# A change to a kernel

A Trainium2 kernel in raw Bass. Each change is traced through the code before it is run; then its result is given, and at the end why.

## The inputs

From the reference program:

~~~python
kernel_name = 'mk_cond_resid_d4_seqx_r4_aca9e0'
~~~

The reference program's inputs, by name, type and shape:

~~~text
x: float32 [64, 64, 512]
itok_B_1_198: int32 [64]
itok_B_0_7: int32 [64]
fside_8xS_0: float32 [8, 64]
L0_cond_weights: float32 [200, 64, 64]
L1_cond_weights: float32 [8, 64, 64]
L2_cond_weights: float32 [8, 64, 64]
L3_cond_Wg: float32 [512, 2048]
L3_cond_Wu: float32 [512, 2048]
L3_cond_Wd: float32 [2048, 512]
L3_cond_Ag: float32 [8, 512, 16]
L3_cond_Bg: float32 [8, 16, 2048]
L3_cond_Au: float32 [8, 512, 16]
L3_cond_Bu: float32 [8, 16, 2048]
L3_cond_Ad: float32 [8, 2048, 16]
L3_cond_Bd: float32 [8, 16, 512]
~~~

## The kernel

This version passes the check below. Parts that the changes do not touch are left out, as marked.

~~~python
from contextlib import ExitStack
import concourse.bass as bass
from concourse import mybir
F32 = mybir.dt.float32
F32R = mybir.dt.float32r
I32 = mybir.dt.int32
U32 = mybir.dt.uint32
ALU = mybir.AluOpType
ACT = mybir.ActivationFunctionType
P = 128
SAMPLES, C, T = 64, 64, 512
ADAPTERS, RANK = 8, 16
HIDDEN = 2048
KC = T // P
BLOCKS = HIDDEN // P
PAIRS = SAMPLES // 2
QUARTERS = 4
QP = PAIRS // QUARTERS
TP = QP // 2
TOK = TP * P
SUPER = BLOCKS // 2
UNITS = BLOCKS + 1
A11, S1, A12, S2, A22_T3, S3, A22 = range(7)
S4 = A22_T3
KH = 2 * TOK
# ... lines 26 to 35 stand in the diff
BDN_AT = 14
# ... lines 37 to 42 stand in the diff
            return ctx.enter_context(nc.sbuf_tensor(name, shape, dt))
        def bank(name):
            return ctx.enter_context(nc.psum_tensor(name, [P, 512], F32))
        def sem(name):
            return ctx.enter_context(nc.semaphore(name))
        xo_hi = sb("xo_hi", [P, 7, KH], F32R)
        xo_lo = sb("xo_lo", [P, 7, KH], F32R)
        acc = sb("acc", [P, 2, QP, T])
# ... lines 51 to 61 stand in the diff
        up0 = sb("up0", [P, TOK])
        up1 = sb("up1", [P, TOK])
        h_hi = sb("h_hi", [P, 2, 2, TOK], F32R)
        h_lo = sb("h_lo", [P, 2, 2, TOK], F32R)
        st_hi = sb("st_hi", [P, 4, WH])
        st_lo = sb("st_lo", [P, 7, WH])
# ... lines 68 to 91 left out
        px = bank("px")
        py = bank("py")
# ... lines 94 to 99 stand in the diff
            return ap.bitcast(F32)
        def part(ap):
            return ap.bitcast(F32R)
# ... lines 103 to 117 left out
        a2_raw = [acc[:, 1, i:i + 2, :].rearrange("p a n -> p (a n)") for i in (0, 6)]
        s_raw = {S1: acc[:, 1, 2:4, :].rearrange("p a n -> p (a n)"), S2: acc[:, 1, 4:6, :].rearrange("p a n -> p (a n)"),
                 S3: vacc[:, :, :].rearrange("p a n -> p (a n)"),
                 S4: wd_raw[:, :, :].rearrange("p a n -> p (a n)")[:, 0:KH]}
        layer_banks = pd + [px, py, pv, pz]
        turn_banks = [py, pv, py, pv]
# ... lines 124 to 131 stand in the diff
        consts = sem("consts")
        pool_step = sem("pool_step")
# ... lines 134 to 144 left out
        pick_made = sem("pick_made")
# ... lines 146 to 156 left out
        o_a2_kept = sem("o_a2_kept")
        o_s1_sum = sem("o_s1_sum")
# ... lines 159 to 166 stand in the diff
        turn_kept = sem("turn_kept")
        s1_summed = sem("s1_summed")
        s2_summed = sem("s2_summed")
        turn_summed = sem("turn_summed")
        turn_hi = sem("turn_hi")
        turn_lo_v = sem("turn_lo_v")
        turn_lo_p = sem("turn_lo_p")
# ... lines 174 to 179 left out
        layer_add = sem("layer_add")
        raw_in = sem("raw_in")
# ... lines 182 to 187 stand in the diff
        b_got_in = [sem(f"b_got_in{t}") for t in range(2)]
        p1_mm = sem("p1_mm")
        p5_mm = sem("p5_mm")
        p6_mm = sem("p6_mm")
        p2_mm = sem("p2_mm")
        p7_mm = sem("p7_mm")
        p3_mm = sem("p3_mm")
        lora22_mm = sem("lora22_mm")
        p4_mm = sem("p4_mm")
        s1_kept = sem("s1_kept")
        s5_kept = sem("s5_kept")
        s2_kept = sem("s2_kept")
        c11_done = sem("c11_done")
        u3_done = sem("u3_done")
        c12_done = sem("c12_done")
        c22_done = sem("c22_done")
        c21_kept = sem("c21_kept")
        silu0_done = sem("silu0_done")
        h_done = [sem(f"h_done{t}") for t in range(2)]
        h_hi_done = [sem(f"h_hi_done{t}") for t in range(2)]
        h_lo_done = [sem(f"h_lo_done{t}") for t in range(2)]
        down_half = sem("down_half")
        down_mm = sem("down_mm")
        down_add = sem("down_add")
        ua_hi_done = sem("ua_hi_done")
        ua_done = sem("ua_done")
# ... lines 214 to 224 left out
        def phase(q, m, t):
            return q * 2 * SUPER + 2 * m + t
        def blocks_done(q, b):
            return q * BLOCKS + b + 1
# ... lines 229 to 254 left out
        def parts_at(q, b):
            return turn_at(q, b - 1)
        def turns(q, j):
            return TP * q + j + 1
        def piece_at(q, b):
            return b + 2 if q == 0 and b + 2 < PIECES else None
        def piece(k):
            if k == 0:
                return slice(0, 4), slice(0, 2 * BW)
# ... lines 264 to 270 stand in the diff
            return [v[:, 0, :], v[:, 1, :]]
        def st_hi_of(lo):
            if lo == 0:
                return part(st_hi[:, :, :])
            return v[:, :, :].rearrange("p a n -> p (a n)")[:, 0:3 * WH].rearrange("p (k n) -> p k n", k=3)
        @block.sync
        def _(sp):
            def load_x(q, t):
                src = x[16 * q + 8 * t:16 * q + 8 * t + 8].rearrange("(q s) c t -> (s c) q t", s=2)
# ... lines 280 to 284 left out
            def next_weights(n):
                for g in range(4):
                    sp.wait_ge(w_done[g], n + 2)
                load_weights(n + 2)
# ... lines 289 to 302 stand in the diff
                sp.wait_ge(b_lo_done, k + 1)
                for g, st in enumerate((st_hi, st_lo)):
# ... lines 305 to 311 stand in the diff
                    sp.dma_start(xops[g, lo:hi, :, first:first + P].rearrange("k p n -> p k n"),
                                 st[:, :, c * P:(c + 1) * P]).then_inc(xops_out[lo // 4], 16)
            def store_last_pairs():
                q = QUARTERS - 1
                for p in range(TP, QP):
                    first = 2 * (QP * q + p)
# ... lines 318 to 320 left out
            def store_y(q, t):
                first = 16 * q + 8 * t
# ... lines 323 to 325 left out
            sp.dma_start(ints[:, 0, :], subject.partition_broadcast(P)).then_inc(ints_in, 16)
            sp.dma_start(w2_four, w2_rows.rearrange("p (j n) -> p j n", j=TP)).then_inc(e0_in, 16)
            sp.dma_start(w1_four, w1_pairs.rearrange("p (j n) -> p j n", j=TP)).then_inc(e0_in, 16)
# ... lines 329 to 339 stand in the diff
            for g in range(4):
                sp.wait_ge(w_done[g], 1)
# ... lines 342 to 348 stand in the diff
                n = unit(q, b)
                if b == 0 and q:
# ... lines 351 to 356 stand in the diff
                        load_b(k + 1)
                    store_b(k)
                if b == 2 and q + 1 < QUARTERS:
                    sp.wait_ge(p2_mm, n + 1)
# ... lines 361 to 364 left out
                if parts_at(q, b) is not None:
                    j = parts_at(q, b)
                    for done, (lo, hi) in ((turn_lo_v, (0, 4)), (turn_lo_p, (4, 7))):
                        sp.wait_ge(turn_hi, 2 * turns(q, j) - (hi == 4))
                        store_parts(0, j, lo, hi, st_hi_of(lo).bitcast(F32))
                        sp.wait_ge(done, turns(q, j))
                        store_parts(1, j, lo, hi, st_lo[:, lo:hi, :])
                if (q, b) == (0, BDN_AT - 1):
# ... lines 373 to 381 stand in the diff
                    for done, k in ((p1_mm, A11), (p5_mm, S1), (p6_mm, S2), (p2_mm, A12), (p7_mm, S3), (p3_mm, S4),
                                    (p4_mm, A22)):
# ... lines 384 to 401 stand in the diff
            chain = [0]
# ... lines 403 to 441 left out
            def down_low(n):
                gp.wait_ge(dn_hi_done, n + 1)
                low(wd_lo[:, n % 2, :], wd_raw[:, n % 2, :], wd_hi[:, n % 2, :]).then_inc(dn_done, 1)
            def h_low(q, b, t):
                gp.wait_ge(h_hi_done[t], blocks_done(q, b))
                low(h_lo[:, t, b % 2, :], (g1 if t else g0)[:, :], h_hi[:, t, b % 2, :]).then_inc(h_lo_done[t], 1)
            for q, b in units():
# ... lines 449 to 451 left out
                if (q, b) == (0, BDN_AT):
                    gp.wait_ge(bdn_hi_done, 1)
                    low(bdn_lo[:, :], st_lo[:, 0:2, :].rearrange("p k n -> p (k n)"), bdn_hi[:, :]
# ... lines 455 to 485 stand in the diff
            def copy(dst, src):
                return act.activation(dst, src, ACT.Copy)
# ... lines 488 to 501 stand in the diff
            act.dma_start(ints[:, 1, :], adapter.partition_broadcast(P)).then_inc(ints_in, 16)
# ... lines 503 to 523 left out
            def keep_s1(n):
                act.wait_ge(p1_mm, n + 1)
                copy(g0[:, :], px[:, :]).then_inc(s1_kept, 1)
            def keep_s5(n):
                act.wait_ge(p5_mm, n + 1)
                copy(up1[:, :], py[:, :]).then_inc(s5_kept, 1)
# ... lines 530 to 545 stand in the diff
                    act.wait_ge(bdown_mm, q * QP + TP * t)
                copy(v_parts(q, t)[0], vacc[:, t, :]).then_inc(v_hi_done, 1)
            def ua_high(q, t, m):
                src = ((g0, up0), (g1, up1))[t][m]
                if q:
                    act.wait_ge(down_mm, 5 * (phase(q - 1, SUPER - 1, t) + 1))
                if (t, m) == (0, 0):
                    act.wait_ge(c11_done, unit(q, -1) + 1)
                elif (t, m) == (0, 1):
                    act.wait_ge(c12_done, unit(q, -1) + 1)
                elif (t, m) == (1, 0):
                    act.wait_ge(c21_kept, unit(q, -1) + 1)
# ... lines 558 to 600 stand in the diff
                    act.wait_ge(turn_mm, turns(q, j))
                    if turns(q, j) > 1:
# ... lines 603 to 610 stand in the diff
                if piece_at(q, b) is not None:
                    b_high(piece_at(q, b))
                if (q, b) == (0, BDN_AT):
                    act.wait_ge(bdn_in, 16)
                    copy(bdn_hi[:, :], st_lo[:, 0:2, :].rearrange("p k n -> p (k n)")).then_inc(bdn_hi_done, 1)
                j = parts_at(q, b)
                if j is not None:
                    act.wait_ge(turn_summed, turns(q, j))
# ... lines 619 to 625 stand in the diff
                    act.activation(g0[:, :], g0[:, :], ACT.Silu).then_inc(silu0_done, 1)
                else:
                    ua_high(q, 0, 0)
                i = pair_at(q, b)
                if i is not None:
                    pair = PAIR_ORDER[i]
# ... lines 632 to 638 stand in the diff
                    if b < 2:
                        act.wait_ge(sel_mm, q * QP + TP)
                    else:
                        act.wait_ge(down_mm, 5 * (phase(q, b // 2 - 1, 0) + 1))
# ... lines 643 to 647 left out
                if b >= 0:
                    if b == 0:
                        act.wait_ge(ua_done, 4 * q + 4)
                    else:
                        act.wait_ge(h_lo_done[1], blocks_done(q, b - 1))
                    act.activation(g1[:, :], px[:, :], ACT.Silu).then_inc(c21_kept, 1)
                else:
# ... lines 655 to 661 stand in the diff
                    if b < 2:
                        act.wait_ge(sel_mm, (q + 1) * QP)
                    elif b % 2 == 0:
                        act.wait_ge(down_half, phase(q, b // 2 - 1, 1) + 1)
# ... lines 666 to 675 left out
        def _(dve):
# ... lines 677 to 717 left out
            def tables():
                link(dve.memset(pattern[:, :, :], 0.0))
                for part in range(2):
                    for term in (part, part + 2):
                        dve.tensor_scalar(pattern[:, part, term * RANK:(term + 1) * RANK], r_int2[:, :],
# ... lines 723 to 737 stand in the diff
                dve.tensor_tensor(to(3), raw_w(1), to(1), ALU.subtract).then_inc(t_done, 1)
            def weights_low(n, g):
                lo, hi = GROUPS[g]
                src = w_raw[:, :, g, :] if g < 3 else w_raw[:, 1:2, 3, :]
                dve.wait_ge(w_hi_done[g], n + 1)
                dve.tensor_tensor(wg_lo[:, lo:hi, :], src, wg_hi[:, lo:hi, :], ALU.subtract).then_inc(w_done[g], 1)
# ... lines 744 to 748 left out
            def o_combine(t):
                dve.wait_ge(of_mm, t + 1)
                dve.tensor_tensor(f_four[t], four((pv, py)[t][:, :]), eb_four[t], ALU.add).then_inc(of_add, 1)
# ... lines 752 to 759 stand in the diff
                for j in range(TP):
                    p = q * QP + TP * t + j
                    if p >= TP:
                        dve.wait_ge(sel_mm, p - TP + 1)
                    dve.tensor_tensor(
                        sel[:, j],
                        pattern[:, :, :].unsqueeze(2).to_broadcast([P, 2, 2, 4 * RANK]),
                        onehot[:, 2 * p:2 * p + 2].unsqueeze(1).unsqueeze(3).to_broadcast([P, 2, 2, 4 * RANK]),
                        ALU.mult).then_inc(sel_done, 1)
# ... lines 769 to 807 left out
            for j in range(TP):
                dve.wait_ge(o_a1_hi, j + 1)
                ins = dve.tensor_tensor(
                    xo_lo[:, A11:A12 + 1:2, :].rearrange("p k (c n) -> p k c n", c=2)[:, :, :, j * P:(j + 1) * P],
                    pd[j][:, :].rearrange("p (k c n) -> p k c n", k=2, c=2),
# ... lines 813 to 820 stand in the diff
            dve.wait_ge(o_s1_sum, 2)
            for j in range(TP):
                dve.tensor_tensor(of_pair(s_raw[S2], j), of_pair(s_raw[S1], j), chunks(pd[j][:, 0:WH]), ALU.subtract
                                  ).then_inc(o_s2_sum, 1)
            o_low(S1, s_raw[S1])
            dve.wait_ge(e_out, 2 * 16)
            for j in range(TP):
                dve.tensor_tensor(of_pair(s_raw[S3], j), chunks(pd[j][:, 0:WH]), of_pair(a2_raw[0], j), ALU.subtract
                                  ).then_inc(o_s3_sum, 1)
            o_low(S2, s_raw[S2])
            dve.wait_ge(o_s2_sum, TP)
            for j in range(TP):
# ... lines 833 to 840 stand in the diff
                dve.wait_ge(turn_kept, g)
                dve.tensor_tensor(a(S1), st_a21[:, :], a(A22), ALU.add).then_inc(s1_summed, 1)
                dve.tensor_tensor(a(S3), a(A11), st_a21[:, :], ALU.subtract)
# ... lines 844 to 846 left out
                dve.tensor_tensor(a(S4), a(A12), a(S2), ALU.subtract).then_inc(turn_summed, 1)
            def token_low(q, j):
# ... lines 849 to 854 stand in the diff
                    dve.wait_ge(down_mm, 5 * d + r + 1)
# ... lines 856 to 868 left out
            def v_mask(q, t):
                first = 2 * (q * QP + TP * t)
# ... lines 871 to 875 left out
            def v_low(q, t):
                dve.wait_ge(v_hi_done, 2 * q + t + 1)
                hi, lo = v_parts(q, t)
                dve.tensor_tensor(lo, vacc[:, t, :], hi, ALU.subtract).then_inc(v_done, 1)
            def finish(q, t, pairs=range(TP)):
                for j in pairs:
                    dve.wait_ge(bdown_mm, q * QP + TP * t + j + 1)
                    dst = acc[:, q % 2, TP * t + j, :]
                    dve.tensor_tensor(dst, finish_bank(q, t, j)[:, :], dst, ALU.add).then_inc(y_add, 1)
            def ua_low(q, t, m, nth):
# ... lines 886 to 891 stand in the diff
                    dve.tensor_tensor(
                        u[:, m, t * TOK:(t + 1) * TOK].rearrange("p (j s c) -> p j s c", j=TP, s=2),
# ... lines 894 to 911 stand in the diff
                    e = made(q, i)
                    dve.wait_ge(e_mm, e)
                    if e > 1:
# ... lines 915 to 945 stand in the diff
                    dve.tensor_tensor(g0[:, :], g0[:, :], up0[:, :], ALU.mult).then_inc(h_done[0], 1)
# ... lines 947 to 970 stand in the diff
                    if last:
                        v_low(q, phase_at[2])
                if b == BLOCKS - 1 and q + 1 < QUARTERS:
# ... lines 974 to 979 left out
        def _(pe):
# ... lines 981 to 1002 left out
            def turn(par, t, j, psum):
                for c in range(KC):
# ... lines 1005 to 1022 stand in the diff
                        if half == 0 and j == 0 and layer:
                            pe.wait_ge(layer_add, layer)
                        if half == 0 and j in (1, 3) and turned:
# ... lines 1026 to 1032 left out
                        else:
                            ins = split_product(pd[j][:, :], [s[:, j * P:(j + 1) * P] for s in hs],
                                                [w[:, half, 0:T] for w in (wd_hi, wd_lo)],
                                                start=(half == 0), stop=(half == 1))
                        if half:
                            ins.then_inc(down_mm, 1)
                        elif r == 4:
                            ins.then_inc(down_half, 1)
            def select(q, t):
                pe.wait_ge(ua_done, 4 * q + 2 * (t + 1))
                for j in range(TP):
                    pe.wait_ge(sel_done, q * QP + TP * t + j + 1)
                    for m, psum in enumerate(((py, pz), (pd[0], pd[1]))[t]):
                        for part, ua in enumerate((h_hi, h_lo)):
                            ins = pe.matmul(psum[:, j * P:(j + 1) * P],
                                            sel[:, j, part].rearrange("p s e -> p (s e)"),
                                            ua[:, t, m, j * P:(j + 1) * P], start=(part == 0), stop=(part == 1))
                    ins.then_inc(sel_mm, 1)
            def finish(q, t):
                pe.wait_ge(v_done, 2 * q + t + 1)
                vs = v_parts(q, t)
                for j in range(TP):
                    cols = slice(j * P, (j + 1) * P)
                    if t and q + 1 < QUARTERS:
                        pe.wait_ge(y_add, q * QP + j + 1)
                    elif t:
                        pe.wait_ge(down_add, added(phase(q, SUPER - 1, 1), j))
                    elif q + 1 == QUARTERS and j == TP - 1:
                        pe.wait_ge(y_add, q * QP + 1)
                    for i, (vp, w) in enumerate(((vs[0], bdn_hi), (vs[0], bdn_lo), (vs[1], bdn_hi))):
                        ins = pe.matmul(finish_bank(q, t, j)[:, :], vp[:, cols], w[:, :], start=(i == 0), stop=(i == 2))
                    ins.then_inc(bdown_mm, 1)
# ... lines 1065 to 1113 left out
            for q, b in units():
# ... lines 1115 to 1118 left out
                first = n == 0
# ... lines 1120 to 1126 stand in the diff
                    pe.wait_ge(o_layer_a, TP + 1)
                if adapters:
# ... lines 1129 to 1147 left out
                if j is not None:
                    pe.wait_ge(layer_add, made(q, 2 * j + 1))
                    pe.wait_ge(down_add, 5 * phases_before(q, b))
                    turn((q + 1) % 2, 0, j, pd[1])
# ... lines 1152 to 1158 stand in the diff
                product(px, S2, False, True).then_inc(p6_mm, 1)
                if i is not None:
# ... lines 1161 to 1164 left out
                if not first:
# ... lines 1166 to 1172 left out
                    ins = product(pz, A12, True, True)
                    if not adapters:
                        pe.wait_ge(b_got_in[0], (q * SUPER + b // 2 + 1) * TP * 16)
# ... lines 1176 to 1182 stand in the diff
                product(px, S3, False, True).then_inc(p7_mm, 1)
                if i is not None:
# ... lines 1185 to 1199 left out
                ins.then_inc(p3_mm, 1)
                if not adapters:
                    pe.wait_ge(c11_done, n + 1)
# ... lines 1203 to 1209 stand in the diff
                ins = product(px, A22, False, True)
                if not adapters:
                    ins = lora(px, b, 0, 1)
# ... lines 1213 to 1287 left out
~~~

## The check

Each version is built for the chip and then run in the instruction-level simulator with its race detector on. The run must end, and the outputs must be finite and agree with the reference within bounds. A version can fail by a data race, a semaphore race, a deadlock, NaN or inf, wrong values, a read of memory that it has not written, or a refusal by the build. The simulator fills memory that was never written with NaN and refuses most reads of bytes that still belong to an earlier tile.

## Change 1, to the kernel above

~~~diff
--- before.py
+++ after.py
@@ -26,10 +26,12 @@
 WH = 2 * P
 DOWN_COLS = T + P
 GROUPS = ((0, 2), (2, 4), (4, 6), (6, 7))
+HIGH_ORDER = (S1, A22, S2, S3, S4)
+LOW_ORDER = (S1, S2, S3, S4, A22)
 PAIR_ORDER = (0, 4, 1, 5, 2, 6, 3, 7)
 PAIRS_FROM = 3
 TURNS_FROM = 5
-WARM_UP = (8, 1, 9, 4)
+WARM_UP = (14, 4, 9, 4)
 SUBJECTS = 200
 BW = 4 * P
 PIECES = SUPER - 1
@@ -37,6 +39,8 @@
 def cond_resid_kernel(nc, x, subject, adapter, w0_rows, w1_pairs, w2_rows, bias_pairs, w_gu, w_dn, b_rows, bd_rows, out):
     b_table = [nc.dram_tensor(f"b_table{m}", (2 * P, BW), F32).ap() for m in range(SUPER)]
     e_table = nc.dram_tensor("e_table", (2 * ADAPTERS * C, P), F32).ap()
+    wg_parts = nc.dram_tensor("wg_parts", (UNITS, P, 2, 7, WH), F32).ap()
+    wd_parts = nc.dram_tensor("wd_parts", (BLOCKS, P, 2, DOWN_COLS), F32).ap()
     xops = nc.dram_tensor("xops", (2, 7, P, KH), F32).ap()
     with ExitStack() as ctx:
         def sb(name, shape, dt=F32):
@@ -51,11 +55,9 @@
         u = sb("u", [P, 2, 2 * TOK], F32R)
         vacc = sb("vacc", [P, 2, TOK])
         w_raw = sb("w_raw", [P, 2, 4, WH])
-        wg_hi = sb("wg_hi", [P, 7, WH], F32R)
-        wg_lo = sb("wg_lo", [P, 7, WH], F32R)
+        wg = sb("wg", [P, 2, 7, WH], F32R)
         wd_raw = sb("wd_raw", [P, 2, DOWN_COLS])
-        wd_hi = sb("wd_hi", [P, 2, DOWN_COLS], F32R)
-        wd_lo = sb("wd_lo", [P, 2, DOWN_COLS], F32R)
+        wd = sb("wd", [P, 2, 2, DOWN_COLS], F32R)
         b_got = sb("b_got", [P, QP, BW], F32R)
         g0 = sb("g0", [P, TOK])
         g1 = sb("g1", [P, TOK])
@@ -94,6 +96,8 @@
         pz = bank("pz")
         pd = [bank(f"pd{i}") for i in range(4)]
         pv = bank("pv")
+        wg_hi, wg_lo = wg[:, 0], wg[:, 1]
+        wd_hi, wd_lo = wd[:, :, 0], wd[:, :, 1]
         def four(ap):
             return ap.rearrange("p (j n) -> p j n", j=TP)
         def raw(ap):
@@ -124,8 +128,8 @@
         ints_in = sem("ints_in")
         bias_in = sem("bias_in")
         e0_in = sem("e0_in")
-        b_in = [sem(f"b_in{i}") for i in range(PIECES)]
-        b_out = [sem(f"b_out{i}") for i in range(PIECES)]
+        b_in = [sem(f"b_in{i}") for i in range(2)]
+        b_out = [sem(f"b_out{i}") for i in range(2)]
         bdn_in = sem("bdn_in")
         e_out = sem("e_out")
         oe_in = [sem(f"oe_in{i}") for i in range(2)]
@@ -159,8 +163,8 @@
         o_s2_sum = sem("o_s2_sum")
         o_s3_sum = sem("o_s3_sum")
         o_s4_sum = sem("o_s4_sum")
-        o_hi = [sem(f"o_hi{k}") for k in range(7)]
-        o_done = [sem(f"o_done{k}") for k in range(7)]
+        o_hi = sem("o_hi")
+        o_done = sem("o_done")
         x_in = [[sem(f"x_in{p}{t}") for t in range(2)] for p in range(2)]
         y_out = [[sem(f"y_out{p}{t}") for t in range(2)] for p in range(2)]
         turn_mm = sem("turn_mm")
@@ -182,6 +186,10 @@
         t_done = sem("t_done")
         w_hi_done = [sem(f"w_hi_done{g}") for g in range(4)]
         w_done = [sem(f"w_done{g}") for g in range(4)]
+        w_out = [sem(f"w_out{g}") for g in range(4)]
+        w_in = [sem(f"w_in{g}") for g in range(4)]
+        dn_out = [sem(f"dn_out{i}") for i in range(2)]
+        parts_in = [sem(f"parts_in{i}") for i in range(2)]
         dn_in = [sem(f"dn_in{i}") for i in range(2)]
         dn_hi_done = sem("dn_hi_done")
         dn_done = sem("dn_done")
@@ -264,7 +272,9 @@
             first = 2 * (k % 2)
             return slice(first, first + 2), slice((k + 1) * BW, (k + 2) * BW)
         def piece_out(k):
-            return (4 if k == 0 else 2) * 16
+            return 16 * sum(4 if i == 0 else 2 for i in range(k % 2, k + 1, 2))
+        def splits(n):
+            return n + 1 < UNITS
         def v_parts(q, t):
             if q + 1 == QUARTERS:
                 return [u[:, g, t * TOK:(t + 1) * TOK] for g in range(2)]
@@ -289,14 +299,35 @@
             def load_down(n):
                 if n >= 2:
                     sp.wait_ge(dn_done, n - 1)
-                sp.dma_start(wd_raw[:, n % 2, :], w_dn[n % BLOCKS]).then_inc(dn_in[n % 2], 16)
+                sp.dma_start(wd_raw[:, n % 2, :], w_dn[n]).then_inc(dn_in[n % 2], 16)
+            def store_weights(n, g):
+                lo, hi = GROUPS[g]
+                sp.wait_ge(w_done[g], n + 1)
+                sp.dma_start(wg_parts[n, :, :, lo:hi, :], raw(wg[:, :, lo:hi, :])).then_inc(w_out[g], 16)
+            def load_parts(n, g):
+                lo, hi = GROUPS[g]
+                sp.wait_ge((p5_mm, p2_mm, p3_mm, p4_mm)[g], n)
+                sp.dma_start(raw(wg[:, :, lo:hi, :]), wg_parts[n % UNITS, :, :, lo:hi, :]).then_inc(w_in[g], 16)
+            def store_down(b):
+                sp.wait_ge(dn_done, b + 1)
+                sp.dma_start(wd_parts[b], raw(wd[:, b % 2])).then_inc(dn_out[b % 2], 16)
+            def load_down_parts(q, b):
+                d = phase(q, b // 2, 0) - 1
+                for half in range(2):
+                    if q == 1 and b == 0:
+                        sp.wait_ge(dn_out[half], SUPER * 16)
+                    if half:
+                        sp.wait_ge(down_mm, 5 * (d + 1))
+                    else:
+                        sp.wait_ge(down_half, d + 1)
+                    sp.dma_start(raw(wd[:, half]), wd_parts[b + half]).then_inc(parts_in[half], 16)
             def load_b(k):
                 slots, cols = piece(k)
                 for before in range(k):
                     if set(range(7)[piece(before)[0]]) & set(range(7)[slots]):
-                        sp.wait_ge(b_out[before], piece_out(before))
+                        sp.wait_ge(b_out[before % 2], piece_out(before))
                 sp.dma_start(st_lo[:, slots, :].rearrange("p g n -> p (g n)"), b_rows[:, cols]
-                             ).then_inc(b_in[k], 16)
+                             ).then_inc(b_in[k % 2], 16)
             def store_b(k):
                 slots, cols = piece(k)
                 sp.wait_ge(b_hi_done, k + 1)
@@ -305,7 +336,7 @@
                     for m in range(cols.start // BW, cols.stop // BW):
                         first = slots.start + (2 * m if k == 0 else 0)
                         sp.dma_start(b_table[m][g * P:(g + 1) * P, :],
-                                     st[:, first:first + 2, :].rearrange("p g n -> p (g n)")).then_inc(b_out[k], 16)
+                                     st[:, first:first + 2, :].rearrange("p g n -> p (g n)")).then_inc(b_out[k % 2], 16)
             def store_parts(g, j, lo, hi, st):
                 for c in range(2):
                     first = c * TOK + j * P
@@ -329,11 +360,10 @@
             sp.wait_ge(ints_in, 2 * 16)
             sp.wait_ge(e0_in, 2 * 16)
             load_weights(0)
-            sp.wait_ge(pick_made, TP)
             load_x(0, 0)
             load_x(0, 1)
+            load_b(0)
             sp.wait_ge(oe_add, 1)
-            load_b(0)
             for s in range(2):
                 sp.dma_start(e_table[s * ADAPTERS * C:(s + 1) * ADAPTERS * C].rearrange("(j p) n -> p j n", p=P),
                              es_four[:, :, (1 - s) * C:(1 - s) * C + P]).then_inc(e_out, 16)
@@ -342,7 +372,9 @@
             load_weights(1)
             store_b(0)
             load_b(1)
-            sp.wait_ge(o_done[S4], 1)
+            for g in range(4):
+                store_weights(0, g)
+            sp.wait_ge(o_done, LOW_ORDER.index(S4) + 1)
             load_down(0)
             load_down(1)
             for q, b in units():
@@ -351,6 +383,11 @@
                     store_y(q - 1, 0)
                 if b == 1 and q:
                     store_y(q - 1, 1)
+                if q and b % 2 and b > 0:
+                    load_down_parts(q, b - 1)
+                parts = not splits(n) and n + 1 < QUARTERS * UNITS
+                if parts and b < BLOCKS - 1:
+                    load_parts(n + 1, 0)
                 k = piece_at(q, b)
                 if k is not None:
                     if k + 1 < PIECES:
@@ -373,9 +410,12 @@
                     for half in range(2):
                         sp.wait_ge(xops_out[half], TP * 64)
                     sp.dma_start(st_lo[:, 0:2, :].rearrange("p k n -> p (k n)"), bd_rows).then_inc(bdn_in, 16)
-                if b >= 1 and b % 2 and b + 1 < BLOCKS:
-                    load_down(blocks_done(q, b))
-                    load_down(blocks_done(q, b) + 1)
+                if q == 0 and b >= 1 and b % 2:
+                    store_down(b - 1)
+                    store_down(b)
+                    if b + 1 < BLOCKS:
+                        load_down(b + 1)
+                        load_down(b + 2)
                 if b == BLOCKS - 1 and q + 1 < QUARTERS:
                     for half in range(2):
                         sp.wait_ge(xops_out[half], TP * (q + 1) * 64)
@@ -384,18 +424,26 @@
                         sp.wait_ge(done, n + 1)
                         for g, xo in enumerate((xo_hi, xo_lo)):
                             sp.dma_start(raw(xo[:, k, :]), xops[g, k]).then_inc(xop_in[k], 16)
-                    next_weights(n)
-                    load_down(blocks_done(q, b))
-                    load_down(blocks_done(q, b) + 1)
-                elif n + 2 < QUARTERS * UNITS:
-                    next_weights(n)
+                        if k in (S1, A12, S4, A22):
+                            g = (S1, A12, S4, A22).index(k)
+                            if q == 0:
+                                sp.wait_ge(w_out[g], UNITS * 16)
+                            load_parts(n + 1, g)
+                elif parts:
+                    for g in range(1, 4):
+                        load_parts(n + 1, g)
+                elif splits(n):
+                    for g in range(4):
+                        store_weights(n + 1, g)
+                    if n + 2 < UNITS:
+                        next_weights(n)
             store_y(QUARTERS - 1, 0)
             store_last_pairs()
             for t in range(2):
                 for half in range(2):
                     sp.wait_ge(y_out[half][t], (1 + TP if t and half == (QUARTERS - 1) % 2 else 2) * 16)
-            for k in range(PIECES):
-                sp.wait_ge(b_out[k], piece_out(k))
+            for k in range(PIECES - 2, PIECES):
+                sp.wait_ge(b_out[k % 2], piece_out(k))
             sp.wait_ge(e_out, 2 * 16)
         @block.gpsimd
         def _(gp):
@@ -455,31 +503,33 @@
                         ).then_inc(bdn_done, 1)
                 if b == -1:
                     continue
-                if b % 2:
-                    down_low(blocks_done(q, b - 2))
-                    down_low(blocks_done(q, b - 1))
+                if b % 2 and q == 0:
+                    down_low(b - 1)
+                    down_low(b)
                 i = pair_at(q, b + 1)
                 if i is not None:
                     gather_pair(q, i)
                 gathers = b % 2 and (q, b) != (QUARTERS - 1, BLOCKS - 1)
                 m, to_q = ((b + 1) // 2, q) if b + 1 < BLOCKS else (0, q + 1)
                 if gathers:
-                    gp.wait_ge(b_out[max(0, m - 1)], piece_out(max(0, m - 1)))
+                    k = max(0, m - 1)
+                    gp.wait_ge(b_out[k % 2], piece_out(k))
                     gp.wait_ge(p3_mm, n + 1)
                     gather_b(to_q, m, 0, range(0, 2))
-                h_low(q, b, 0)
+                if q == 0:
+                    h_low(q, b, 0)
                 j = parts_at(q, b)
-                if j is not None:
+                if j is not None and q == 0:
                     gp.wait_ge(turn_hi, 2 * turns(q, j))
                     low(part(st_lo[:, 4:7, :]), st_lo[:, 4:7, :], st_hi_of(4)).then_inc(turn_lo_p, 1)
                 if gathers:
                     gather_b(to_q, m, 0, range(2, TP))
-                if b == BLOCKS - 1:
+                if b == BLOCKS - 1 and q == 0:
                     h_low(q, b, 1)
                 if gathers:
                     gp.wait_ge(p4_mm, n + 1)
                     gather_b(to_q, m, 1)
-                if b < BLOCKS - 1:
+                if b < BLOCKS - 1 and q == 0:
                     h_low(q, b, 1)
         @block.scalar
         def _(act):
@@ -488,14 +538,18 @@
             def weights_high(n, g):
                 lo, hi = GROUPS[g]
                 act.wait_ge(t_done, 4 * n + (1, 3, 2, 4)[g])
+                if n:
+                    act.wait_ge(w_out[g], n * 16)
                 src = w_raw[:, :, g, :] if g < 3 else w_raw[:, 1:2, 3, :]
                 copy(wg_hi[:, lo:hi, :], src).then_inc(w_hi_done[g], 1)
             def down_high(n):
                 act.wait_ge(dn_in[n % 2], (n // 2 + 1) * 16)
+                if n >= 2:
+                    act.wait_ge(dn_out[n % 2], n // 2 * 16)
                 copy(wd_hi[:, n % 2, :], wd_raw[:, n % 2, :]).then_inc(dn_hi_done, 1)
             def b_high(k):
                 slots, _ = piece(k)
-                act.wait_ge(b_in[k], 16)
+                act.wait_ge(b_in[k % 2], (k // 2 + 1) * 16)
                 copy(part(st_hi[:, slots, :]), st_lo[:, slots, :]).then_inc(b_hi_done, 1)
             def add_bias(dst, psum, pair):
                 return act.activation(dst, psum, ACT.Identity, bias=bias[:, pair:pair + 1])
@@ -530,16 +584,9 @@
             def keep_s2(n):
                 act.wait_ge(p6_mm, n + 1)
                 copy(up0[:, :], px[:, :]).then_inc(s2_kept, 1)
-            for k, summed in ((S1, o_s1_sum), (S2, o_s2_sum), (S3, o_s3_sum), (S4, o_s4_sum)):
+            def sum_high(k, summed):
                 act.wait_ge(summed, 2 if k == S1 else TP)
-                copy(xo_hi[:, k, :], s_raw[k]).then_inc(o_hi[k], 1)
-                if k == S1:
-                    keep_s1(0)
-                    copy(xo_hi[:, A22, :], a2_raw[1]).then_inc(o_hi[A22], 1)
-                if k == S2:
-                    keep_s5(0)
-                if k == S3:
-                    keep_s2(0)
+                copy(xo_hi[:, k, :], s_raw[k]).then_inc(o_hi, 1)
             def v_high(q, t):
                 act.wait_ge(v_masked, 2 * q + t + 1)
                 if q + 1 < QUARTERS:
@@ -558,43 +605,56 @@
                 else:
                     act.wait_ge(u3_done, unit(q, -1) + 1)
                 copy(h_hi[:, t, m, :], src[:, :]).then_inc(ua_hi_done, 1)
-            def down_highs(q, b):
-                B = q * BLOCKS + b - 1
-                d = phase(q, b // 2 - 1, 1) if b > 1 else phase(q - 1, SUPER - 1, 1)
-                if d >= 0:
-                    act.wait_ge(down_half, d + 1)
-                down_high(B)
-                if d >= 0:
-                    act.wait_ge(down_mm, 5 * (d + 1))
-                down_high(B + 1)
+            sum_high(S1, o_s1_sum)
+            keep_s1(0)
+            copy(xo_hi[:, A22, :], a2_raw[1]).then_inc(o_hi, 1)
+            sum_high(S2, o_s2_sum)
+            keep_s5(0)
+            sum_high(S3, o_s3_sum)
+            weights_high(1, 0)
+            sum_high(S4, o_s4_sum)
+            keep_s2(0)
+            ua_high(0, 0, 0)
+            act.wait_ge(p2_mm, 1)
+            weights_high(1, 1)
+            ua_high(0, 1, 1)
+            ua_high(0, 0, 1)
+            weights_high(1, 2)
+            act.wait_ge(p4_mm, 1)
+            copy(g1[:, :], px[:, :]).then_inc(c21_kept, 1)
+            ua_high(0, 1, 0)
+            weights_high(1, 3)
             for q, b in units():
                 n = unit(q, b)
-                last = n + 1 == QUARTERS * UNITS
-                if b % 2 and b > 1:
-                    down_highs(q, b)
+                if n == 0:
+                    continue
+                if b % 2 and b > 1 and q == 0:
+                    d = phase(q, b // 2 - 1, 1)
+                    act.wait_ge(down_half, d + 1)
+                    down_high(b - 1)
+                    act.wait_ge(down_mm, 5 * (d + 1))
+                    down_high(b)
                 if b == -1 and q:
                     v_high(q - 1, 0)
                 if b == 0:
                     act.wait_ge(ua_done, 4 * q + 2)
-                elif n:
+                else:
                     act.wait_ge(h_lo_done[0], blocks_done(q, b - 1))
-                if n:
-                    keep_s1(n)
+                keep_s1(n)
                 if b == 0:
                     act.wait_ge(ua_done, 4 * q + 4)
-                elif n:
+                else:
                     act.wait_ge(h_done[1], blocks_done(q, b - 1))
-                if n:
-                    keep_s5(n)
-                if not last and b > 1:
+                keep_s5(n)
+                if splits(n) and b > 1:
                     weights_high(n + 1, 0)
-                if b != 0 and n:
+                if b != 0:
                     act.wait_ge(h_done[0], blocks_done(q, b - 1))
-                if n:
-                    keep_s2(n)
-                if b == 1:
-                    down_highs(q, b)
-                if not last and b <= 1:
+                keep_s2(n)
+                if (q, b) == (0, 1):
+                    down_high(0)
+                    down_high(1)
+                if splits(n) and b <= 1:
                     weights_high(n + 1, 0)
                 j = turn_at(q, b)
                 if j is not None:
@@ -603,8 +663,8 @@
                         for half in range(2):
                             act.wait_ge(xops_out[half], (turns(q, j) - 1) * 64)
                     if (q, j) == (0, 0):
-                        for k in range(PIECES):
-                            act.wait_ge(b_out[k], piece_out(k))
+                        for k in range(PIECES - 2, PIECES):
+                            act.wait_ge(b_out[k % 2], piece_out(k))
                     copy(st_lo[:, A11:A12 + 1:2, :], pd[1][:, :].rearrange("p (k n) -> p k n", k=2))
                     copy(st_a21[:, :], pd[3][:, 0:WH])
                     copy(st_lo[:, A22, :], pd[3][:, WH:2 * WH]).then_inc(turn_kept, 1)
@@ -619,7 +679,7 @@
                     copy(st_hi_of(0), st_lo[:, 0:4, :]).then_inc(turn_hi, 1)
                     copy(st_hi_of(4), st_lo[:, 4:7, :]).then_inc(turn_hi, 1)
                 act.wait_ge(p2_mm, n + 1)
-                if not last:
+                if splits(n):
                     weights_high(n + 1, 1)
                 if b >= 0:
                     act.wait_ge(c11_done, n + 1)
@@ -632,7 +692,7 @@
                     act.wait_ge(layer_mm, made(q, i))
                     add_bias(acc[:, (q + 1) % 2, pair, :], pd[0][:, :], (q + 1) * QP + pair).then_inc(layer_add, 1)
                 act.wait_ge(p3_mm, n + 1)
-                if not last:
+                if splits(n):
                     weights_high(n + 1, 2)
                 if b >= 0:
                     act.wait_ge(h_done[0], blocks_done(q, b))
@@ -655,7 +715,7 @@
                     if q:
                         act.wait_ge(h_lo_done[1], blocks_done(q, -1))
                     copy(g1[:, :], px[:, :]).then_inc(c21_kept, 1)
-                if not last:
+                if splits(n):
                     weights_high(n + 1, 3)
                 if b >= 0:
                     act.wait_ge(h_done[1], blocks_done(q, b))
@@ -723,15 +783,10 @@
                                           0.0, None, ALU.is_equal)
                 link(dve.tensor_scalar(onehot[:, :], adf[:, :], p_f[:, 0:1], None, ALU.is_equal))
             def sums(n):
-                first_sums(n)
-                second_sums(n)
-            def first_sums(n):
                 raw_w, to = (lambda g: w_raw[:, 0, g, :]), (lambda g: w_raw[:, 1, g, :])
                 dve.wait_ge(raw_in, (n + 1) * 16)
                 dve.tensor_tensor(to(0), raw_w(3), raw_w(0), ALU.subtract).then_inc(t_done, 1)
                 dve.tensor_tensor(to(2), raw_w(2), raw_w(3), ALU.subtract).then_inc(t_done, 1)
-            def second_sums(n):
-                raw_w, to = (lambda g: w_raw[:, 0, g, :]), (lambda g: w_raw[:, 1, g, :])
                 dve.wait_ge(t_done, 4 * n + 1)
                 dve.tensor_tensor(to(1), raw_w(2), to(0), ALU.subtract).then_inc(t_done, 1)
                 dve.wait_ge(t_done, 4 * n + 3)
@@ -752,8 +807,8 @@
             def of_pair(ap, j):
                 return ap.rearrange("p (c n) -> p c n", c=2)[:, :, j * P:(j + 1) * P]
             def o_low(k, src):
-                dve.wait_ge(o_hi[k], 1)
-                dve.tensor_tensor(xo_lo[:, k, :], src, xo_hi[:, k, :], ALU.subtract).then_inc(o_done[k], 1)
+                dve.wait_ge(o_hi, HIGH_ORDER.index(k) + 1)
+                dve.tensor_tensor(xo_lo[:, k, :], src, xo_hi[:, k, :], ALU.subtract).then_inc(o_done, 1)
             def chunks(ap):
                 return ap.rearrange("p (c n) -> p c n", c=2)
             def selectors(q, t):
@@ -813,8 +868,10 @@
                     xo_hi[:, A11:A12 + 1:2, :].rearrange("p k (c n) -> p k c n", c=2)[:, :, :, j * P:(j + 1) * P],
                     ALU.subtract)
             ins.then_inc(o_a1_done, 1)
-            selectors(0, 0)
+            sums(1)
             for i in range(2):
+                if i:
+                    selectors(0, 0)
                 both = [a.rearrange("p (c n) -> p c n", c=2)[:, :, 2 * i * P:2 * (i + 1) * P] for a in (s_raw[S1], *a2_raw)]
                 dve.wait_ge(o_a2_kept, 2 * (i + 1))
                 dve.tensor_tensor(both[0], both[1], both[2], ALU.add).then_inc(o_s1_sum, 1)
@@ -833,8 +890,6 @@
                 dve.tensor_tensor(of_pair(s_raw[S4], j), chunks(pd[j][:, WH:2 * WH]), of_pair(s_raw[S2], j), ALU.subtract
                                   ).then_inc(o_s4_sum, 1)
             o_low(S3, s_raw[S3])
-            o_low(S4, s_raw[S4])
-            o_low(A22, a2_raw[1])
             def token_sums(q, j):
                 a = lambda k: st_lo[:, k, :]
                 g = turns(q, j)
@@ -849,6 +904,10 @@
                 dve.wait_ge(turn_hi, 2 * turns(q, j) - 1)
                 dve.tensor_tensor(part(st_lo[:, 0:4, :]), st_lo[:, 0:4, :], st_hi_of(0), ALU.subtract
                                   ).then_inc(turn_lo_v, 1)
+                if q:
+                    dve.wait_ge(turn_hi, 2 * turns(q, j))
+                    dve.tensor_tensor(part(st_lo[:, 4:7, :]), st_lo[:, 4:7, :], st_hi_of(4), ALU.subtract
+                                      ).then_inc(turn_lo_p, 1)
             def add_down(q, m, t):
                 d = phase(q, m, t)
                 for r, j in enumerate(order(d)):
@@ -886,6 +945,22 @@
                 src = ((g0, up0), (g1, up1))[t][m]
                 dve.wait_ge(ua_hi_done, 4 * q + nth)
                 dve.tensor_tensor(h_lo[:, t, m, :], src[:, :], h_hi[:, t, m, :], ALU.subtract).then_inc(ua_done, 1)
+            def c11(n):
+                dve.wait_ge(p2_mm, n + 1)
+                dve.wait_ge(s1_kept, n + 1)
+                dve.tensor_tensor(g0[:, :], pz[:, :], g0[:, :], ALU.add).then_inc(c11_done, 1)
+            def u3(n):
+                dve.wait_ge(p7_mm, n + 1)
+                dve.wait_ge(s5_kept, n + 1)
+                dve.tensor_tensor(up1[:, :], px[:, :], up1[:, :], ALU.add).then_inc(u3_done, 1)
+            def c12(n):
+                dve.wait_ge(p3_mm, n + 1)
+                dve.wait_ge(s2_kept, n + 1)
+                dve.tensor_tensor(up0[:, :], py[:, :], up0[:, :], ALU.add).then_inc(c12_done, 1)
+            def h_low(q, b, t):
+                dve.wait_ge(h_hi_done[t], blocks_done(q, b))
+                dve.tensor_tensor(h_lo[:, t, b % 2, :], (g1 if t else g0)[:, :], h_hi[:, t, b % 2, :], ALU.subtract
+                                  ).then_inc(h_lo_done[t], 1)
             def select(q, t):
                 dve.wait_ge(sel_mm, q * QP + TP * (t + 1))
                 for m, psum in enumerate(((py, pz), (pd[0], pd[1]))[t]):
@@ -894,18 +969,35 @@
                         psum[:, :].rearrange("p (j s c) -> p j s c", j=TP, s=2),
                         half_mask[:, :].unsqueeze(1).unsqueeze(3).to_broadcast([P, TP, 2, C]),
                         ALU.mult).then_inc(u_done, 1)
+            c11(0)
+            o_low(S4, s_raw[S4])
+            o_low(A22, a2_raw[1])
+            ua_low(0, 0, 0, 1)
+            u3(0)
+            weights_low(1, 0)
+            c12(0)
+            weights_low(1, 1)
+            ua_low(0, 1, 1, 2)
+            ua_low(0, 0, 1, 3)
+            weights_low(1, 2)
+            ua_low(0, 1, 0, 4)
+            select(0, 0)
+            weights_low(1, 3)
+            selectors(0, 1)
             for q, b in units():
                 n = unit(q, b)
                 last = n + 1 == QUARTERS * UNITS
-                if not last and b > 0:
+                if n == 0:
+                    continue
+                if splits(n) and b > 0:
                     sums(n + 1)
                 if parts_at(q, b) is not None:
                     token_sums(q, parts_at(q, b))
-                if b == -1 and q:
+                if b == -1:
                     v_low(q - 1, 0)
                 if b == 0 and q:
                     v_low(q - 1, 1)
-                if not last and b > 0:
+                if splits(n) and b > 0:
                     weights_low(n + 1, 0)
                 i = pair_at(q, b)
                 if i is not None:
@@ -915,31 +1007,24 @@
                         dve.wait_ge(layer_mm, e - 1)
                     dve.tensor_tensor(f_one[:, :], pd[2][:, 0:P], eb_one[:, i % 2, :], ALU.add
                                       ).then_inc(f_done, 1)
-                dve.wait_ge(p2_mm, n + 1)
-                dve.wait_ge(s1_kept, n + 1)
-                dve.tensor_tensor(g0[:, :], pz[:, :], g0[:, :], ALU.add).then_inc(c11_done, 1)
-                if not last and b <= 0:
-                    first_sums(n + 1)
-                behind = b <= 0 or parts_at(q, b) is not None
-                if not last and not behind:
+                c11(n)
+                behind = b == 0 or parts_at(q, b) is not None
+                if splits(n) and b == 0:
+                    sums(n + 1)
+                if splits(n) and not behind:
                     weights_low(n + 1, 1)
-                dve.wait_ge(p7_mm, n + 1)
-                dve.wait_ge(s5_kept, n + 1)
-                dve.tensor_tensor(up1[:, :], px[:, :], up1[:, :], ALU.add).then_inc(u3_done, 1)
-                if not last and b <= 0:
-                    second_sums(n + 1)
+                u3(n)
                 if b == -1:
                     ua_low(q, 0, 0, 1)
                 if b == 0:
                     select(q, 1)
-                if not last and b <= 0:
+                if splits(n) and b == 0:
                     weights_low(n + 1, 0)
-                if not last and behind and b:
+                if splits(n) and behind:
                     weights_low(n + 1, 1)
                 if parts_at(q, b) is not None:
                     token_low(q, parts_at(q, b))
-                dve.wait_ge(p3_mm, n + 1)
-                dve.tensor_tensor(up0[:, :], py[:, :], up0[:, :], ALU.add).then_inc(c12_done, 1)
+                c12(n)
                 if b >= 0:
                     dve.wait_ge(silu0_done, blocks_done(q, b))
                     dve.wait_ge(c12_done, n + 1)
@@ -947,24 +1032,23 @@
                     dve.wait_ge(lora22_mm, blocks_done(q, b))
                     dve.wait_ge(u3_done, n + 1)
                     dve.tensor_tensor(up1[:, :], pz[:, :], up1[:, :], ALU.add).then_inc(c22_done, 1)
-                    if b == 0:
-                        weights_low(n + 1, 1)
-                    if not last:
+                    if splits(n):
                         weights_low(n + 1, 2)
+                    if q:
+                        h_low(q, b, 0)
                     dve.wait_ge(c21_kept, n + 1)
                     dve.wait_ge(c22_done, blocks_done(q, b))
                     dve.tensor_tensor(g1[:, :], g1[:, :], up1[:, :], ALU.mult).then_inc(h_done[1], 1)
-                    if not last:
+                    if splits(n):
                         weights_low(n + 1, 3)
+                    if q:
+                        h_low(q, b, 1)
                 else:
                     ua_low(q, 0, 1, 2)
                     ua_low(q, 1, 1, 3)
-                    weights_low(n + 1, 2)
                     ua_low(q, 1, 0, 4)
                     select(q, 0)
-                    if q:
-                        finish(q - 1, 0)
-                    weights_low(n + 1, 3)
+                    finish(q - 1, 0)
                     selectors(q, 1)
                 for phase_at in down_phases(q, b):
                     add_down(*phase_at)
@@ -1005,18 +1089,26 @@
                     ins = pe.transpose(psum[:, c * P:(c + 1) * P], acc[:, par, TP * t + j, c * P:(c + 1) * P],
                                        ident[:, :])
                 return ins
+            def weights_ready(n, g):
+                if n < UNITS:
+                    pe.wait_ge(w_done[g], n + 1)
+                else:
+                    pe.wait_ge(w_in[g], (n - UNITS + 1) * 16)
             def tokens_ready(q, k):
                 if q:
                     pe.wait_ge(xop_in[k], q * 2 * 16)
                 elif k in (A11, A12):
                     pe.wait_ge(o_a1_done, 1)
                 else:
-                    pe.wait_ge(o_done[k], 1)
+                    pe.wait_ge(o_done, LOW_ORDER.index(k) + 1)
             def down(q, m, t, layer=0, turned=0, finished=0):
                 d = phase(q, m, t)
                 for half in range(2):
                     pe.wait_ge(h_lo_done[t], q * BLOCKS + 2 * m + half + 1)
-                    pe.wait_ge(dn_done, q * BLOCKS + 2 * m + half + 1)
+                    if q == 0:
+                        pe.wait_ge(dn_done, 2 * m + half + 1)
+                    else:
+                        pe.wait_ge(parts_in[half], ((q - 1) * SUPER + m + 1) * 16)
                     for r, j in enumerate(order(d)):
                         if half == 0 and d:
                             pe.wait_ge(down_add, added(d - 1, j))
@@ -1120,7 +1212,7 @@
                 if first:
                     for a in range(2):
                         first_turn(a)
-                pe.wait_ge(w_done[0], n + 1)
+                weights_ready(n, 0)
                 if n:
                     pe.wait_ge(c21_kept, n)
                 else:
@@ -1152,7 +1244,7 @@
                     turn((q + 1) % 2, 1, j, pd[3]).then_inc(turn_mm, 1)
                 if first:
                     warm_up(WARM_UP[3], pv)
-                pe.wait_ge(w_done[1], n + 1)
+                weights_ready(n, 1)
                 pe.wait_ge(s1_kept, n + 1)
                 if adapters:
                     tokens_ready(q, S2)
@@ -1176,7 +1268,7 @@
                         pe.wait_ge(u_done, 4 * q + 2)
                         ins = lora(pz, b, 0, 0)
                     ins.then_inc(p2_mm, 1)
-                pe.wait_ge(w_done[2], n + 1)
+                weights_ready(n, 2)
                 pe.wait_ge(s2_kept, n + 1)
                 if adapters:
                     tokens_ready(q, S3)
@@ -1203,7 +1295,7 @@
                     pe.wait_ge(b_got_in[1], (q * SUPER + b // 2 + 1) * TP * 16)
                     pe.wait_ge(u_done, 4 * q + 4)
                     lora(pz, b, 1, 1, start=True).then_inc(lora22_mm, 1)
-                pe.wait_ge(w_done[3], n + 1)
+                weights_ready(n, 3)
                 pe.wait_ge(u3_done, n + 1)
                 if adapters:
                     tokens_ready(q, A22)
~~~

### Trace

1. The diff, in order.
- Constants: `HIGH_ORDER` and `LOW_ORDER` are added, and `WARM_UP` counts change.
- DRAM: `wg_parts` and `wd_parts` hold the split weights.
- SBUF: `wg` and `wd` merge the high and low tiles, with views under the old names.
- Semaphores: `b_in` and `b_out` shrink to two each, `o_hi` and `o_done` to one each. `w_out`, `w_in`, `dn_out` and `parts_in` are new.
- `piece_out` becomes cumulative, and `splits(n)` is `n + 1 < UNITS`.
- SP: stores and reloads of parts are added. The `pick_made` wait goes, and `load_b(0)` moves ahead of the `oe_add` wait.
- GpSimd: down, h and turn lows run for q == 0 only.
- ACT: a straight-line prologue stands for unit 0, and the loop has `if n == 0: continue`. Weight and down highs are split only in the first quarter.
- DVE: the same prologue scheme, `sums` is merged, and h lows move here for q > 0.
- PE: `weights_ready`, `tokens_ready` and `down` wait on the new names.

2. Merged weight tiles. `wg[:, 0]` is [P, 7, WH] and `wd[:, :, 0]` is [P, 2, DOWN_COLS]. These match the old shapes, and the total bytes do not change, so no space question arises.

3. Does sharing `b_out` let increments of two pieces meet one wait? `piece_out(0)` = 64, `piece_out(1)` = 32, `piece_out(2)` = 96, `piece_out(3)` = 64. `load_b(2)` overlaps piece 0 in slots 0 and 1 and waits `b_out[0]` >= 64 before it is issued. `store_b(2)` comes later on the same issuing engine, so the 64 can come only from piece 0. `load_b(3)` waits `b_out[1]` >= 32 likewise. `b_in[0]` reaches 16 for piece 0 and 32 for piece 2, whose load follows that wait. The Trainium skill's page on DMA warns that two DMAs in flight on one semaphore can fill each other's count; here same-parity loads are serialised. Closed by `sp.wait_ge(b_out[before % 2], piece_out(before))`.

4. Shared `o_hi`. ACT issues S1, A22, S2, S3, S4, which is `HIGH_ORDER`. DVE issues S1, S2, S3, S4, A22, which is `LOW_ORDER`. The index plus one is the right count in each wait. SP's `LOW_ORDER.index(S4) + 1` is 4. Closed.

5. Prologue progress for unit 1. SP waits `w_done[g]` >= 1, then runs `load_weights(1)`, `store_b(0)`, `load_b(1)` and `store_weights(0, g)`. DVE `sums(1)` waits `raw_in` >= 32. The low splits of unit 0 are not in the printed DVE text after that point, so they belong to lines left out before it. `weights_high(1, 0)` waits `t_done` >= 5 and `w_out[0]` >= 16, both supplied by these instructions. `store_b(0)` needs `b_hi_done` >= 1, so `b_high(0)` must be in the left-out ACT prologue.

6. What did ACT's unit 0 do before, and is it all in the new prologue? Old unit 0 is (q, b) = (0, -1):
- `keep_s1(0)`, `keep_s5(0)`, `keep_s2(0)`: present.
- `weights_high(1, 0..3)`: present.
- the four `ua_high` calls: present.
- `copy(g1[:, :], px[:, :]).then_inc(c21_kept, 1)`: present.
- `if piece_at(q, b) is not None: b_high(piece_at(q, b))`: at loop level. `piece_at(0, -1)` is `-1 + 2` = 1, below `PIECES` = 7, so the old loop ran `b_high(1)`.

The new prologue has no `b_high` among its added lines, and `if n == 0: continue` skips the loop's call. Is piece 1 served elsewhere? The left-out ACT lines are unchanged; a `b_high(1)` there would have duplicated the loop's call in the passing kernel. The next call is at b = 0 with `b_high(2)`. Piece 1 has no high split and `b_hi_done` lacks one increment.

7. Who waits for it? SP's loop is not skipped at n = 0. There k = 1: `load_b(2)`, then `store_b(1)`, which holds `sp.wait_ge(b_hi_done, k + 1)`, that is 2. The value is 1. Behind it in SP's stream, in the same unit, stand `store_weights(1, g)` and `next_weights(0)`, which issues `load_weights(2)`.

8. Could the later `b_high(2)` supply the missing count? ACT at n = 1 (b = 0) takes `keep_s1(1)`, `keep_s5(1)` and `keep_s2(1)`. Then `if splits(n) and b <= 1: weights_high(n + 1, 0)` comes before the `piece_at` line. `weights_high(2, 0)` waits `t_done` >= 4*2 + 1 = 9. After `sums(1)`, `t_done` is 8. It also waits `w_out[0]` >= 32, from `store_weights(1, 0)`, which is behind SP's stop as well.

9. Can DVE give `t_done` = 9? In unit 1 it runs `c11(1)` and then `sums(2)`, whose first line is `dve.wait_ge(raw_in, (n + 1) * 16)` = 48. Only `load_weights(2)` brings the third 16, and SP stands before it. The cycle is: SP waits for ACT's second `b_hi_done`; ACT waits for `t_done` 9 and `w_out[0]` 32; both depend on SP passing `store_b(1)`. An earlier stop on ACT or DVE would not break it, since no engine except ACT increments `b_hi_done` in printed code.

10. Remaining places. For later quarters, `load_parts(n + 1, g)` waits for the last product of group g through `(p5_mm, p2_mm, p3_mm, p4_mm)[g]`, but at unit 16 the final-unit branch issues loads after waits of n + 1 on S1, A12, S4 and A22, and `w_out[g]` >= 17*16 confirms the stores. `load_down_parts(1, 0)` waits `dn_out[half]` >= 8*16, equal to eight stores of each parity. ACT's `dn_out[n % 2]` >= `n // 2 * 16` guards the overwrite of a tile being stored. These close.

11. `load_x` without `pick_made`, and the earlier `load_b(0)`, depend on aliases of `acc` and `st_lo` in left-out lines, so they stay undecided: a possible race only.

12. Weighing. The lost `b_high(1)` holds on every schedule and stops the kernel within its second unit, with SP, ACT and DVE in a closed wait. The undecided prologue moves are merely possible. The forecast is a deadlock.

Verdict before the run: it deadlocks (chance of passing: 6 in 100).

### Result

The version failed with a data race.

~~~text
RaceCondition: Single-core race (core 0)
READ(h_hi) without proper synchronization with prior op WRITE(h_hi) which is Activation instruction #38, but this READ is only synchronized with Activation instructions through #37.
Prior Instruction I-2419 : ACT Activation wait:S[c12_done]>=1 out=[dt.float32r@h_hi_set+512:[[2048, 128], [1, 512]]] in=[dt.float32@up0_set:[[512, 128], [1, 512]], 0, 1, 0] func=ActivationFunctionType.Copy  update:S[ua_hi_done]++1
Current Instruction I-7357 :  PE Matmult out=[dt.float32@pz_set:[[512, 128], [1, 128]]] in=[dt.float32r@h_hi_set+512:[[2048, 128], [1, 128]], dt.float32r@sel_set:[[1024, 128], [1, 128]]] start_tensor_calc=True stop_tensor_calc=False tile_size=(128, 128) tile_position=(0, 0) 
~~~

## Trying a fix

PE reads `h_hi` at +512, slot t=0, m=1, while I-2419, ACT's #38, writes it after `c12_done` >= 1: `ua_high(0, 0, 1)`. PE is ordered only through #37, its predecessor `ua_high(0, 1, 1)`. The new prologue swapped these two, and DVE's lows follow: `ua_done` 2 now certifies (0, 0) and (1, 1). PE's `select(0, 0)` still waits for 2, but its second operand is the third. Waiting for 3 keeps the new order; 4 would add an unneeded dependence on `p4_mm`. Later quarters keep the old order, and `select(0, 1)` waits for 4. The prologue also lost unit 0's `b_high(1)`, as step 6 found; its unmet `store_b(1)` wait would show next. It returns at its old place, before the `p2_mm` wait.

~~~diff
--- before.py
+++ after.py
@@ -616,4 +616,5 @@
             keep_s2(0)
             ua_high(0, 0, 0)
+            b_high(1)
             act.wait_ge(p2_mm, 1)
             weights_high(1, 1)
@@ -1132,5 +1133,5 @@
                             ins.then_inc(down_half, 1)
             def select(q, t):
-                pe.wait_ge(ua_done, 4 * q + 2 * (t + 1))
+                pe.wait_ge(ua_done, 4 * q + (3 if (q, t) == (0, 0) else 2 * (t + 1)))
                 for j in range(TP):
                     pe.wait_ge(sel_done, q * QP + TP * t + j + 1)
~~~

Count 3 covers both `h_hi` and `h_lo` halves of t=0, and comes after `c12(0)` has read `py`. It needs only `p3_mm`, so the wait closes no cycle. `b_high(1)` waits for `load_b(1)`, which SP issues before the `store_weights(0, 0)` that ACT's `weights_high(1, 0)` already needed. The chief risk is a later fault: DVE's `h_low` in later quarters may wait for a down phase whose additions stand behind it. Chance of passing: 55 in 100.

The patched version passed the check.

The run confirms that both hunks together pass the simulator; the patched version was not run on a chip. The wait for 3 cures the race and keeps the prologue's order. Neither hunk was tested alone, so the hang without `b_high(1)` rests on the code.

"It needs only `p3_mm`" is false: `ua_low(0, 0, 1, 3)` also stands behind `weights_low(1, 1)`, which needs `w_hi_done[1]` and, through ACT, `w_out[1]`. PE's call of `select(0, 0)` stands in left-out lines, so it is the passing run, not the printed code, that shows that the longer wait closes no cycle.

Nor is `b_high(1)` quite at its old place: it stands before the `p2_mm` wait, but `ua_high(0, 0, 0)` now runs ahead of it, and the `c11_done` wait there already needs `p2_mm`.

## Why change 1 failed

A count of one engine's compute increments orders a consumer behind those that came first, not behind a later one. Here the rule comes from the code's counts. Before the change, DVE ran `ua_low(q, 0, 0, 1)` and `ua_low(q, 0, 1, 2)` first in unit 0 too, so count 2 meant both halves of t = 0.

`h_lo` was exposed in the same way as `h_hi`. A chip can be harmed: the Trainium skill's architecture page says that engines are ordered only by semaphores, so PE could read stale halves.

The trace in hindsight. Step 6 was true but stopped short. It listed "the four `ua_high` calls: present" and checked presence, not order. No step visited PE's `select` or its line `pe.wait_ge(ua_done, 4 * q + 2 * (t + 1))`.

The DVE loop still shows the old order: `ua_low(q, 0, 0, 1)`, `ua_low(q, 0, 1, 2)`, `ua_low(q, 1, 1, 3)`, `ua_low(q, 1, 0, 4)`. Setting the new prologue beside it shows (1, 1) in second place.

The lost `b_high(1)` of steps 6 to 9 is supported by the code, and the patched version restores it. The resulting hang was not run to. Step 12 went from the hang straight to a forecast of deadlock, without asking whether PE reaches `select(0, 0)` first; the message shows that the race was reported first.

To carry over. When a change reorders producers that increment one shared semaphore, recompute at every consumer which buffers each waited count now covers, not merely whether all the producers are still present.
